# A change to a kernel

A Trainium2 kernel in raw Bass. Each change is traced through the code before it is run; then its result is given, and at the end why.

## The inputs

From the reference program:

~~~python
kernel_name = 'mk_decoder_postln_d2_seqx_r8_8e0897'
~~~

The reference program's inputs, by name, type and shape:

~~~text
x: float32 [4, 256, 256]
ctx_512: float32 [4, 512, 64]
L0_attn_Wq: float32 [256, 256]
L0_attn_Wk: float32 [256, 256]
L0_attn_Wv: float32 [256, 256]
L0_attn_Wo: float32 [256, 256]
L0_xattn_Wq: float32 [2048, 256]
L0_xattn_w_kc_q: float32 [16, 128, 192]
L0_xattn_w_kc_kv: float32 [16, 128, 64]
L0_xattn_W_qr: float32 [16, 192, 64]
L0_xattn_W_kr: float32 [16, 64, 64]
L0_xattn_Wo: float32 [256, 2048]
L0_ffn_gate_w: float32 [8, 256]
L0_ffn_w13: float32 [8, 512, 256]
L0_ffn_w2: float32 [8, 256, 256]
L0_ffn_sw1: float32 [256, 256]
L0_ffn_sw2: float32 [256, 256]
L0_ffn_sw3: float32 [256, 256]
L0_ffn_expert_bias: float32 [8]
L1_attn_w_qkv: float32 [768, 256]
L1_attn_q_norm_w: float32 [256]
L1_attn_k_norm_w: float32 [256]
L1_attn_w_o: float32 [256, 256]
L1_xattn_Wq: float32 [2048, 256]
L1_xattn_w_kc_q: float32 [16, 128, 192]
L1_xattn_w_kc_kv: float32 [16, 128, 64]
L1_xattn_W_qr: float32 [16, 192, 64]
L1_xattn_W_kr: float32 [16, 64, 64]
L1_xattn_Wo: float32 [256, 2048]
L1_ffn_gate_w: float32 [32, 256]
L1_ffn_Wg: float32 [32, 256, 96]
L1_ffn_Wu: float32 [32, 256, 96]
L1_ffn_Wd: float32 [32, 96, 256]
L1_ffn_cWg: float32 [16, 256, 128]
L1_ffn_cWu: float32 [16, 256, 128]
L1_ffn_cWd: float32 [16, 128, 256]
~~~

## The kernel

This version passes the check below. Parts that the changes do not touch are left out, as marked.

~~~python
from contextlib import ExitStack
import numpy as np
import concourse.bass as bass
from concourse import mybir
F32 = mybir.dt.float32
F32R = mybir.dt.float32r
BF16 = mybir.dt.bfloat16
I32 = mybir.dt.int32
U32 = mybir.dt.uint32
ALU = mybir.AluOpType
ACT = mybir.ActivationFunctionType
AX = mybir.AxisListType
P = 128
B, S, D = 4, 256, 256
NT = B * S // P
DC = D // P
L, DK = 512, 64
KC = L // P
H, K, DQ = 16, 128, 192
NPAIR = H // 2
UNITS = B * NPAIR * 2 * 2
# ... lines 22 to 35 left out
def program(nc, a, out):
    ctx = ExitStack()
    with ctx:
# ... lines 39 to 47 left out
        ps = [ctx.enter_context(nc.psum_tensor(f"ps{i}", [P, 512], F32)) for i in range(8)]
        def sem(name):
            return ctx.enter_context(nc.semaphore(name))
        def at(kb, n, dt=F32, pattern=None, **k):
            words = n if dt != BF16 else n // 2
            v = mem[:, int(kb * 256):int(kb * 256) + words]
            v = v if dt == F32 else v.bitcast(dt)
            return v.rearrange(pattern, **k) if pattern else v
# ... lines 56 to 58 left out
        ident = at(204, P)
        identb = at(204.5, P, BF16)
        small = at(17, 7 * 256)
        KV = at(24, B * KC * 2 * DK, pattern="p (n c d) -> p n c d", c=2, d=DK)
        KH, KL = ([rat(kb + 2 * b, L) for b in range(B)] for kb in (32, 192))
        QS = [rat(40 + 2 * h, B * S // 2) for h in range(H)]
        PW = at(72, NPAIR * D, pattern="p (g n) -> p g n", g=NPAIR)
        PR = [at(kb, L) for kb in (80, 82, 84, 86, 200, 202)]
        SB = [0, 1, 2, 7]
        CT = [at(kb, NPAIR * B * S, pattern="p (g s) -> p g s", g=NPAIR) for kb in (144, 136)]
        PT = [at(88 + 8 * i, 4 * 2 * S, pattern="p (k h s) -> p k h s", k=KC, h=2) for i in range(2)]
        AR = 104
# ... lines 71 to 77 left out
        ld = {}
        def load(eng, name, dst, src):
            ld[name] = sem("ld_" + name) if name not in ld else ld[name]
            eng.dma_start(dst, src).then_inc(ld[name], 16)
        def declare(*names):
            for n in names:
                ld[n] = sem("ld_" + n)
        declare("x", "xT", "a0qk", "a0v", "a0o", "kv", "ident", "x0fold", "x0proj")
# ... lines 86 to 90 left out
        def link(eng, s, key, ins):
            steps[key] += 1
            ins.then_inc(s, 1)
            eng.wait_ge(s, steps[key])
        a0_qk, a0_qk_ev, a0_v, a0_v_ev = sem("a0_qk"), sem("a0_qk_ev"), sem("a0_v"), sem("a0_v_ev")
# ... lines 96 to 102 stand in the diff
        x_pv, x_ctx = sem("context_psum"), sem("context_ready")
        s_out = sem("out_stored")
        raw_ld = [sem(f"raw_loaded{i}") for i in range(3)]
        q_a, q_c, q_d = sem("q_exponents"), sem("q_rounded"), sem("q_clipped")
        declare("sw", "route", "a1w", "a1tab", "a1n", "x1proj", "x1fold", "x1q", "x1tab")
# ... lines 108 to 139 left out
        A0 = [at(80 + 2 * i, DC * D, pattern="p (m f) -> p m f", m=DC) for i in range(2)]
        AT0 = [at(84 + 2 * i, DC * D, pattern="p (c e) -> p c e", c=DC) for i in range(2)]
        a0nm, a0sum, a0rec = (col(2 * B).rearrange("p (b m) -> p b m", m=2) for _ in range(3))
        SC0 = float(1.0 / np.sqrt(8))
        F0 = AR + 8
# ... lines 145 to 162 stand in the diff
        rnd_w = (at(136, 512), [at(138, 512, BF16), at(139, 512, BF16)])
        rnd_a = (at(80, 512), [at(82, 512, BF16), at(83, 512, BF16)])
        wq8 = at(112, NW8 * 512, BF16, "p (k n) -> p k n", k=NW8)
        w13T = at(136, DC * E0 * 2 * HID, BF16, "p (c n) -> p c n", c=DC)
        w2T = at(152, 2 * E0 * D, BF16, "p (c n) -> p c n", c=2)
# ... lines 168 to 208 left out
        wq_1 = at(136, H * D, pattern="p (h d) -> p h d", h=H)
        kcq_1 = at(152, H * DQ, pattern="p (h q) -> p h q", h=H)
        kckv_1 = at(164, H * DK, pattern="p (h d) -> p h d", h=H)
        wo_1 = at(168, H * D, pattern="p (h n) -> p h n", h=H)
        wqr_1 = at(184, H * DQ, pattern="p (h q) -> p h q", h=H)
        wkr_1 = at(196, H * DK, pattern="p (h d) -> p h d", h=H)
        W2 = at(104, 2 * NPAIR * 3 * DK, pattern="p (v g c d) -> p v g c d", v=2, g=NPAIR, c=3)
        AQ = at(168, DC * H * DQ, pattern="p (c n) -> p c n", c=DC)
        qtab = at(128, 2 * 3 * S, pattern="p (v c s) -> p v c s", v=2, c=3)
        QR = [at(80 + 12 * i, 3 * 2 * 512, pattern="p (c v s) -> p c v s", c=3, v=2) for i in range(2)]
        slots = nc.dram_tensor("slots", ((DUMMY + 1) * P, ROW), F32).ap()
        sums = [nc.dram_tensor(f"sums{i}", (B * S + P, D), F32).ap() for i in range(2)]
# ... lines 221 to 240 left out
        posf = at(59.5, NT * K1, pattern="p (t j) -> p t j", j=K1)
        pos = at(59.75, NT * K1).bitcast(I32).rearrange("p (t j) -> p t j", j=K1)
        counts, tiles_of, start_of, end_of, shift_of = (at(61 + 0.125 * i, 1) for i in range(5))
        from_start, from_end, inside = (at(62 + 0.25 * i, 64) for i in range(3))
        table = at(63, 4 * 64, pattern="p (k i) -> p k i", k=4)
# ... lines 246 to 251 stand in the diff
                return v.rearrange("(k p) d -> p k d", p=P)
            load(sp, "xT", XT, a["xT"])
            load(sp, "a0qk", wqk, a["a0_wqk"])
            load(sp, "a0v", wv0, a["a0_wv"])
            load(sp, "x", XW, a["x"])
            load(sp, "ident", ident, a["ident"])
# ... lines 258 to 264 stand in the diff
                load(sp, "x0proj", dst, a[name])
            load(sp, "route", gate0, a["f0_gate"])
            load(sp, "route", gate1, a["f1_gate"])
            load(sp, "route", iota, a["iota"])
            load(sp, "route", bias0, a["f0_bias"])
# ... lines 270 to 276 stand in the diff
                if k == 0:
                    sp.wait_ge(ld["route"], 80)
                    sp.dma_start(blocks_of(sums[0])[:, NT:NT + 1, :], empty_row[:, 0:D].unsqueeze(1)).then_inc(s_fill, 16)
                    sp.dma_start(blocks_of(sums[1]), empty_row[:, 0:D].unsqueeze(1).to_broadcast([P, NT + 1, D])).then_inc(s_fill, 16)
                b0, b1 = 11 * k, min(11 * k + 11, DUMMY + 1)
# ... lines 282 to 336 left out
        def _(pe):
            def keep_clock(count, bank, moving):
                for _ in range(count):
                    pe.matmul(bank, identb, moving, start=True, stop=True)
            def output_and_layernorm(n, product, router=None):
                last = n == SUBLAYERS - 1
                def transposes(t):
# ... lines 344 to 347 left out
                    for c in range(DC):
                        mm = pe.transpose(ps[4 + t % 2][:, c * P:(c + 1) * P], X[:, t, c * P:(c + 1) * P], ident)
                    mm.then_inc(xTp_ready, 1)
                def logits(t):
                    dst, gate, done, per = router
                    pe.wait_ge(xT_ready, NT * n + t + 1)
                    if t == 0:
                        pe.wait_ge(ld["route"], 80)
# ... lines 356 to 359 left out
                        mm.then_inc(done, 1)
                for t in range(NT):
                    g = NT * n + t
                    if g >= 2:
                        pe.wait_ge(y_added, g - 1)
# ... lines 365 to 370 stand in the diff
                    for t in range(NT - 2, NT + 1):
                        if t < NT:
                            transposes(t)
                        if router:
                            logits(t - 1)
            def channel_attention():
                pe.wait_ge(ld["xT"], 16)
                pe.wait_ge(ld["a0qk"], 16)
# ... lines 379 to 385 left out
                pe.wait_ge(ld["a0v"], 16)
# ... lines 387 to 403 left out
                def probs_transposed(b):
# ... lines 405 to 407 left out
                    for c in range(DC):
                        for m in range(DC):
                            mm = pe.transpose(ps[6 + b % 2][:, c * D + m * P:c * D + (m + 1) * P],
                                              A0[b % 2][:, m, c * P:(c + 1) * P], ident)
# ... lines 412 to 425 left out
                pe.wait_ge(ld["ident"], 16)
# ... lines 427 to 431 left out
            def channel_attention_out(t, bank):
                if t == 0:
                    pe.wait_ge(ld["a0o"], 16)
                pe.wait_ge(a0_o_ev, t // 2 + 1)
                for m in range(DC):
                    mm = pe.matmul(bank, oT0[:, m, t * P:(t + 1) * P], wo0[:, m, :], start=m == 0, stop=m == DC - 1)
                return mm
            def context_transposed(lay):
                pe.wait_ge(kv_rot, 2)
                for b in range(B):
                    if b >= 2:
                        pe.wait_ge(kvt_ev, B * lay + b - 1)
                    for k in range(KC):
# ... lines 445 to 484 stand in the diff
                    for p in range(2):
                        for hh in range(2):
                            h = 2 * (2 * g + p) + hh
                            mm = pe.matmul(dst[64 * hh:64 * hh + 64, p * D:(p + 1) * D], kckv[:, h, :], wo[:, h, :],
                                           start=True, stop=True)
                    mm.then_inc(fold_mm, 1)
# ... lines 491 to 497 stand in the diff
                        pe.wait_ge(x_qlo, k - 3)
                    elif half == 1:
                        pe.wait_ge(x_exp, UNITS // 2 - 3 + p)
                    for c in range(DC):
                        mm = pe.matmul(ps[SB[k % 4]][:, :], NW[:, c, p * P:(p + 1) * P],
                                       XT[:, c, half * 512:(half + 1) * 512], start=c == 0, stop=c == DC - 1)
                    mm.then_inc(x_q, 1)
            def turned_probs_wait(lay, j, eng=pe):
                if lay == 0:
                    eng.wait_ge(x_tev_a, j + 1)
                elif j % 2:
# ... lines 509 to 511 left out
            def cross_attention(lay, first, end):
                u0, g0 = UNITS * lay, UNITS // 4 * lay
                for i in range(first, end + 8):
                    if i < end:
                        if i % (UNITS // 2) == 0:
# ... lines 517 to 519 left out
                            pe.wait_ge(kvt_ev, B * lay + B)
                        g, qt, hh = i // 4, i // 2 % 2, i % 2
                        b, p = g // NPAIR, g % NPAIR
                        if i >= 4:
                            pe.wait_ge(x_exp, u0 + i - 3)
                        q = QS[2 * p + hh][:, (b % 2) * S + qt * P:(b % 2) * S + (qt + 1) * P]
# ... lines 526 to 528 left out
                    if first <= j < end:
# ... lines 530 to 532 left out
                        for k in range(KC):
                            mm = pe.transpose(ps[3 + j % 2][:, k * P:(k + 1) * P], PR[j % 6][:, k * P:(k + 1) * P], ident)
                        mm.then_inc(x_t, 1)
                    g, k = i // 4 - 2, i % 4
                    if first <= 4 * g:
                        b = g // NPAIR
# ... lines 539 to 543 left out
                        for hh in range(2):
                            mm = pe.matmul(ps[5 + g % 2][64 * hh:64 * hh + 64, 0:S], KV[:, b * KC + k, 0, :],
                                           PT[g % 2][:, k, hh, :], start=k == 0, stop=k == KC - 1)
                        if k == KC - 1:
                            mm.then_inc(x_pv, 1)
            def cross_attention_out(lay):
                def product(t, bank):
                    pe.wait_ge(x_ctx, UNITS // 4 * lay + (NPAIR if t < 2 else UNITS // 4))
                    for p in range(NPAIR):
                        mm = pe.matmul(bank, CT[lay][:, p, t * P:(t + 1) * P], PW[:, p, :], start=p == 0, stop=p == NPAIR - 1)
                    return mm
                return product
            def experts_layer0():
# ... lines 557 to 590 left out
                pe.wait_ge(ld["sw"], 48)
# ... lines 592 to 634 left out
            def experts_layer0_out(t, bank):
# ... lines 636 to 638 left out
                for c in range(2):
                    pe.matmul(bank, shT[:, c, t * P:(t + 1) * P], sw2T[:, c, :], start=c == 0, stop=False)
                for j in range(2):
                    for e in range(E0):
                        for c in range(2):
                            mm = pe.matmul(bank, HM[2 * (t // 4) + j][:, e, c, (t % 4) * P:(t % 4 + 1) * P],
                                           w2T[:, c, e * D:(e + 1) * D], start=False, stop=j == c == 1 and e == E0 - 1)
                return mm
            def window_attention():
                pe.wait_ge(ld["a1w"], 48)
                def transposes(t):
# ... lines 650 to 654 left out
                    for k, src in enumerate((SQ, SK)):
                        for c in range(8):
                            mm = pe.transpose(ps[4 + 2 * k + c // 4][:, (c % 4) * P:(c % 4 + 1) * P],
                                              src[t % 2][:, c * P:(c + 1) * P].bitcast(F32), ident)
# ... lines 659 to 676 left out
                for n in range(U1 + 6):
# ... lines 678 to 682 left out
                    if n < U1:
# ... lines 684 to 689 left out
                        rows = slice(64 * (i % 2), 64 * (i % 2) + 64)
# ... lines 691 to 703 left out
                    if 0 <= j < U1:
# ... lines 705 to 707 left out
                        for c in range(4):
                            mm = pe.transpose(ps[3 + j % 2][:, c * P:(c + 1) * P], pr1[j % 5][:, c * P:(c + 1) * P], ident)
# ... lines 710 to 726 left out
            def window_attention_out(t, bank):
                pe.wait_ge(a1_ao, 12 * (t // 2) + (12 if t % 2 else 4))
                for c in range(4):
                    mm = pe.matmul(bank, aT1[:, c, t * P:(t + 1) * P], wo1[c // 2][:, c % 2, :], start=c == 0, stop=c == 3)
                return mm
# ... lines 732 to 738 stand in the diff
                pe.wait_ge(a1_ao, U1)
                fold_outputs(bank, kckv_1, wo_1)
                pe.wait_ge(ld["x1fold"], 32)
                for g in range(NPAIR // 2):
                    for v in range(2):
                        dst, r = bank(), slice(64 * v, 64 * v + 64)
                        for p in range(2):
                            h = 2 * (2 * g + p)
                            o = 3 * DK * p
                            for c, hd, q0 in ((0, h, 0), (2, h + 1, 64)):
                                pe.matmul(dst[:, o + c * DK:o + (c + 1) * DK], wqr_1[r, hd, q0:q0 + P],
                                          wkr_1[r, hd, :], start=True, stop=True)
                            for vv in range(2):
                                rr, q0 = slice(64 * vv, 64 * vv + 64), 0 if v else P
                                mm = pe.matmul(dst[rr, o + DK:o + 2 * DK], wqr_1[rr, h + v, q0:q0 + 64],
                                               wkr_1[rr, h + v, :], start=True, stop=True)
                        mm.then_inc(fold_mm, 1)
                pe.wait_ge(ld["x1q"], 32)
                for h in range(H):
                    dst = bank()
                    for c in range(DC):
                        mm = pe.matmul(dst[:, c * DQ:(c + 1) * DQ], wq_1[:, h, c * P:(c + 1) * P], kcq_1[:, h, :],
                                       start=True, stop=True)
                    mm.then_inc(fold_mm, 1)
            def queries_layer1(half):
                def narrow(k):
                    p = k % NPAIR
# ... lines 766 to 768 left out
                    if k == NPAIR:
# ... lines 770 to 773 left out
                    dst, src = ps[4 + k % 2], QR[k % 2]
                    for v in range(2):
                        for hh, c in ((0, 0), (1, 2)):
                            pe.matmul(dst[64 * hh:64 * hh + 64, :], W2[:, v, p, c, :], src[:, c, v, :], start=v == 0, stop=False)
                    for hh in range(2):
                        mm = pe.matmul(dst[64 * hh:64 * hh + 64, :], W2[:, hh, p, 1, :], src[:, 1, hh, :], start=False, stop=True)
# ... lines 780 to 786 stand in the diff
                        q = 3 * k + ch
                        if q == 3:
                            pe.wait_ge(kvt_ev, 2 * B)
                        if q >= 4:
                            pe.wait_ge(x_rope, q - 3)
# ... lines 792 to 799 left out
                narrow((half + 1) * NPAIR - 1)
# ... lines 801 to 816 left out
            def experts_layer1():
                pe.wait_ge(e_tabs, 1)
                at_large, at_small = {}, {}
                def rows_turned(i):
# ... lines 821 to 823 left out
                    for c in range(DC):
                        mm = pe.transpose(ps[i % 2][:, c * P:(c + 1) * P], rows1[:, i % 8, c * P:(c + 1) * P], ident)
                    mm.then_inc(e_xt, 1)
                def gates(i):
# ... lines 828 to 832 left out
                    elif chunk < MIDDLE:
# ... lines 834 to 847 left out
                def acts_turned(i):
# ... lines 849 to 851 left out
                    pe.transpose(ps[4 + i % 2][0:I1, 0:P], ab1[:, i % 2, 0:I1], ident)
                    pe.transpose(ps[4 + i % 2][:, P:2 * P], ab1[:, i % 2, I1:I1 + IC1], ident).then_inc(e_t, 1)
# ... lines 854 to 861 left out
                for n in range(TILES + 2):
                    if n + 1 < TILES:
                        rows_turned(n + 1)
                    if n < TILES:
                        gates(n)
                    if 1 <= n <= TILES:
                        acts_turned(n - 1)
                    if n >= 2:
# ... lines 870 to 876 stand in the diff
            experts_layer0()
            output_and_layernorm(2, experts_layer0_out)
# ... lines 879 to 885 stand in the diff
                cross_attention(1, half * UNITS // 2, (half + 1) * UNITS // 2)
            output_and_layernorm(4, cross_attention_out(1), (lambda t: ps[RB[t // 2]][:, t % 2 * E1:(t % 2 + 1) * E1], gate1, e_log, 2))
            dispatch_layer1()
            experts_layer1()
        @block.vector
# ... lines 891 to 896 stand in the diff
                    dve.wait_ge(rstd_ready, g + 1)
                    dve.tensor_scalar(X[:, t, :], X[:, t, :], aggr[:, t, 0:1], rstd[:, t:t + 1],
                                      ALU.subtract, ALU.mult).then_inc(xn_ready, 1)
                for t in range(NT):
                    g = NT * n + t
                    if g == 0:
                        dve.wait_ge(ld["x"], 16)
                    dve.wait_ge(o_ready, g + 1)
                    dve.tensor_tensor(X[:, t, :], ps[2 + t % 2][:, 0:D], X[:, t, :], ALU.add).then_inc(y_added, 1)
                    dve.wait_ge(y_added, g + 1)
                    step(dve.bn_stats(stats, X[:, t, :]))
                    dve.bn_aggr(aggr[:, t, :], stats).then_inc(var_ready, 1)
# ... lines 909 to 914 stand in the diff
                    dve.wait_ge(a0_v, k + 1)
                    dve.tensor_copy(vT[:, k // 2, (k % 2) * 512:(k % 2 + 1) * 512], ps[2 + k % 2][:, :]).then_inc(a0_v_ev, 1)
                def neg_max(b):
                    dve.wait_ge(a0_s, b + 1)
                    sc = ps[4 + b % 2][:, :].rearrange("p (m f) -> p m f", m=DC)
# ... lines 920 to 933 left out
            def context_transposed(lay):
                for b in range(B):
# ... lines 936 to 939 left out
                    dve.tensor_tensor(KL[b], ps[6 + b % 2][:, :], KH[b].bitcast(F32), ALU.subtract).then_inc(kvt_ev, 1)
            def low_queries(k, bank):
                dve.wait_ge(x_qhi, k + 1)
                for hh in range(2):
                    r, o = slice(64 * hh, 64 * hh + 64), slice(64 - 64 * hh, 128 - 64 * hh)
# ... lines 945 to 968 stand in the diff
                    if lay == 0 and i % (UNITS // 2) == 0 and i < end:
                        for k in range(8 * (2 * i // UNITS), 8 * (2 * i // UNITS) + 8):
                            low_queries(k, SB[k % 4])
                    if i < end:
                        dve.wait_ge(x_s, u0 + i + 1)
# ... lines 974 to 995 left out
            def exponents(k, src, part=None):
                pw, st, hi, lo = blkP[k % 2], blkS[k % 2], blkC[k % 2], blkN[k % 2]
                ex = expo[k % 2]
                if part in (None, 0):
# ... lines 1000 to 1003 left out
                    step(dve.tensor_scalar(ex.bitcast(I32), src.bitcast(I32), 0x7F800000, None, ALU.bitwise_and))
                if part in (None, 1):
                    step(dve.tensor_reduce(pw, by_block(src), AX.X, ALU.max, apply_absolute_value=True))
# ... lines 1007 to 1021 left out
            def experts_layer0():
                dve.wait_ge(ld["route"], 80)
# ... lines 1024 to 1121 left out
            def window_attention():
                dve.wait_ge(ld["a1n"], 16)
                dve.wait_ge(ld["a1tab"], 32)
# ... lines 1125 to 1135 left out
                for t in range(NT + 2):
                    if t < NT:
# ... lines 1138 to 1147 left out
                        src = qh[t % 2].rearrange("p (h d) -> p h d", d=HD1)
                        rot = rb.rearrange("p (h d) -> p h d", d=HD1)
                        for lo, hi in ((0, hf), (hf, 0)):
                            last = dve.tensor_tensor(rot[:, :, lo:lo + hf], src[:, :, hi:hi + hf],
# ... lines 1152 to 1193 left out
            def fold_layer1():
                f = FOLDS0
                def copy(f, dst, src):
                    dve.wait_ge(fold_mm, f + 1)
                    dve.tensor_copy(dst, src).then_inc(fold_ev, 1)
                for g in range(NPAIR // 2):
                    copy(f, PW[:, 2 * g:2 * g + 2, :], ps[6 + f % 2][:, :].rearrange("p (a b) -> p a b", a=2))
                    f += 1
                for g in range(NPAIR // 2):
                    for v in range(2):
                        copy(f, W2[:, v, 2 * g:2 * g + 2, :, :].rearrange("p g c d -> p (g c d)"), ps[6 + f % 2][:, 0:6 * DK])
                        f += 1
                for h in range(H):
                    copy(f, AQ[:, :, h * DQ:(h + 1) * DQ], ps[6 + f % 2][:, 0:2 * DQ].rearrange("p (c q) -> p c q", c=DC))
                    f += 1
            def rotated_queries(half):
                dve.wait_ge(ld["x1tab"], 16)
                if half == 1:
                    dve.wait_ge(x_pv, UNITS // 4 + UNITS // 8)
                for k in range(half * NPAIR, (half + 1) * NPAIR):
                    if k >= 2:
                        dve.wait_ge(x_q2, k - 1)
                    for ch in range(3):
                        q = 3 * k + ch
                        dve.wait_ge(x_q1, q + 1)
                        bank = ps[SB[q % 4]]
                        for v in range(2):
                            if ch != 1:
                                last = dve.tensor_tensor(QR[k % 2][:, ch, v, :].rearrange("p (b s) -> p b s", b=2),
                                                         bank[:, :].rearrange("p (b s) -> p b s", b=2),
                                                         qtab[:, v, ch, :].unsqueeze(1).to_broadcast([P, 2, S]), ALU.mult)
                                continue
                            for hh in range(2):
                                r = slice(64 * hh, 64 * hh + 64)
                                last = dve.tensor_tensor(QR[k % 2][64 * v:64 * v + 64, 1, hh, :].rearrange("p (b s) -> p b s", b=2),
                                                         bank[r, :].rearrange("p (b s) -> p b s", b=2),
                                                         qtab[r, v, 1, :].unsqueeze(1).to_broadcast([64, 2, S]), ALU.mult)
                        last.then_inc(x_rope, 1)
                    if k % NPAIR:
                        low_queries(16 + k - 1, 4 + (k - 1) % 2)
                low_queries(16 + k, 4 + k % 2)
            def route_layer1(b):
                two = slice(2 * b, 2 * b + 2)
# ... lines 1237 to 1267 left out
            def tables_layer1():
                r = slice(0, E1)
# ... lines 1270 to 1288 left out
            def experts_layer1():
# ... lines 1290 to 1333 left out
                    step(dve.bn_stats(stats, X[:, t, :]))
                    dve.bn_aggr(aggr[:, t, :], stats).then_inc(var_ready, 1)
                    dve.wait_ge(var_ready, g + 1)
                    if t >= 1:
                        normalise(t - 1)
# ... lines 1339 to 1345 stand in the diff
            experts_layer0()
            output_and_layernorm(2)
            window_attention()
            output_and_layernorm(3)
            fold_layer1()
# ... lines 1351 to 1353 left out
                cross_attention(1, half * UNITS // 2, (half + 1) * UNITS // 2)
            output_and_layernorm(4)
            for b in range(B):
                route_layer1(b)
            tables_layer1()
# ... lines 1359 to 1368 stand in the diff
                                   ps[4 + t % 2][:, 0:D].rearrange("p (c s) -> p c s", c=DC), ACT.Copy)\
                       .then_inc(xT_ready, 1)
            def channel_attention():
                for t in range(NT):
                    act.wait_ge(a0_qk, t + 1)
                    act.activation(qk[:, t, :], ps[t % 2][:, :], ACT.Copy).then_inc(a0_qk_ev, 1)
# ... lines 1375 to 1384 left out
                for b in range(B):
# ... lines 1386 to 1388 left out
                    act.activation(oT0[:, :, b * S:(b + 1) * S],
                                   ps[b % 2][:, :].rearrange("p (m s) -> p m s", m=DC), ACT.Copy).then_inc(a0_o_ev, 1)
            def high_queries(k, bank):
                for hh in range(2):
                    r = slice(64 * hh, 64 * hh + 64)
                    last = act.activation(QS[2 * (k % NPAIR) + hh][r, :], ps[bank][r, :], ACT.Copy)
                last.then_inc(x_qhi, 1)
            def cross_attention(lay, first, end):
                u0, g0 = UNITS * lay, UNITS // 4 * lay
                for i in range(first, end + 9):
# ... lines 1399 to 1411 left out
                    if first <= j < end and (lay == 0 or j % 2 == 0):
# ... lines 1413 to 1416 left out
                        act.activation(PT[g % 2][:, :, j % 2, (j // 2 % 2) * P:(j // 2 % 2 + 1) * P],
                                       ps[3 + j % 2][:, :].rearrange("p (k s) -> p k s", k=KC), ACT.Copy)\
                           .then_inc(x_tev_a, 1)
                    g = i // 4 - 3
                    if i % 4 == 0 and first <= 4 * g:
                        b, p = g // NPAIR, g % NPAIR
                        act.wait_ge(x_pv, g0 + g + 1)
                        act.activation(CT[lay][:, p, b * S:(b + 1) * S], ps[5 + g % 2][:, 0:S], ACT.Copy).then_inc(x_ctx, 1)
            def experts_layer0():
                act.wait_ge(f_log, 1)
                act.activation(score0.rearrange("p t e -> p (t e)"), ps[0][:, 0:NT * E0], ACT.Sigmoid).then_inc(f_sig, 1)
                for f in range(NW8 // 2):
                    act.wait_ge(f_wt, f + 1)
                    dst = w13T[:, :, f * 512:(f + 1) * 512] if f < 8 else w2T[:, :, (f - 8) * 512:(f - 7) * 512]
                    act.activation(dst, ps[4 + f % 2][:, :].bitcast(BF16).rearrange("p (c n) -> p c n", c=DC), ACT.Copy)\
                       .then_inc(f_wt_ev, 1)
                for f in range(4 * E0):
                    act.wait_ge(f_mr, f + 1)
                    act.activation(mrow[:, f // 2, (f % 2) * 512:(f % 2 + 1) * 512], ps[4 + f % 2][:, :], ACT.Copy)\
                       .then_inc(f_mr_ev, 1)
                def turned(s, done, bank, ev):
                    act.wait_ge(done, s + 1)
                    act.activation(qT8[:, s, :, :], ps[bank + s % 2][:, :].bitcast(BF16).rearrange("p (c t) -> p c t", c=DC),
                                   ACT.Copy).then_inc(ev, 1)
# ... lines 1441 to 1465 left out
            def window_attention():
                def high_parts(t):
# ... lines 1468 to 1472 left out
                    for dst, o in ((q[:, :, :, 0, :], 0), (k[:, :, 0, :, :], D)):
                        src = qk1[t % 2][:, o:o + D].rearrange("p (h d) -> p h d", d=HD1).unsqueeze(2)
                        last = act.activation(dst, src.to_broadcast([P, NH1, 2, HD1]), ACT.Copy)
                    last.then_inc(a1_gh, 1)
                for t in range(NT + 2):
                    if t < NT:
# ... lines 1479 to 1483 left out
                        act.activation(V1[t][:, :, 0, :], ps[2 * (t % 2) + 1][:, 0:D].rearrange("p (h d) -> p h d", d=HD1), ACT.Copy)\
# ... lines 1485 to 1489 left out
                    if j >= 0:
                        act.wait_ge(a1_tp, j + 1)
                        for bank, dst, c in ((4, qS, 0), (5, qS, 4), (6, kS, 0)):
                            last = act.activation(dst[j // 2][:, c:c + 4, (j % 2) * P:(j % 2 + 1) * P],
                                                  ps[bank][:, :].rearrange("p (c s) -> p c s", c=4), ACT.Copy)
                        last.then_inc(a1_tev, 1)
                for n in range(U1 + 4):
# ... lines 1497 to 1510 left out
                    if 0 <= j < U1:
# ... lines 1512 to 1514 left out
                        act.activation(PTh[j % 3], ps[3 + j % 2][:, :], ACT.Copy).then_inc(a1_th, 1)
            def narrow_queries(half):
                for k in range(half * NPAIR, (half + 1) * NPAIR):
                    act.wait_ge(x_q2, k + 1)
                    high_queries(16 + k, 4 + k % 2)
            def experts_layer1():
                for b in range(B):
                    two = slice(2 * b, 2 * b + 2)
# ... lines 1523 to 1527 left out
                def rows_turned(i):
# ... lines 1529 to 1531 left out
                    act.activation(xT1[:, i % 2, :, :], ps[i % 2][:, 0:D].rearrange("p (c s) -> p c s", c=DC), ACT.Copy).then_inc(e_xte, 1)
                rows_turned(0)
                for n in range(TILES):
                    if n + 1 < TILES:
                        rows_turned(n + 1)
                    act.wait_ge(e_gu, n + 1)
                    if n >= 2:
# ... lines 1539 to 1544 stand in the diff
            experts_layer0()
            output_and_layernorm(2)
            window_attention()
            output_and_layernorm(3)
            for half in range(2):
# ... lines 1550 to 1554 left out
        def _(pool):
# ... lines 1556 to 1564 left out
            def rotate_context():
                pool.wait_ge(ld["kv"], 32)
# ... lines 1567 to 1570 left out
                hf = DK // 2
                pool.tensor_tensor(by_batch(KV[:, :, 0, :], 0, DK), by_batch(kvraw, 0, DK), table(0, 0, DK), ALU.mult)
                pool.tensor_tensor(by_batch(kvtmp, 0, hf), by_batch(kvraw, hf, DK), table(1, 0, hf), ALU.mult)
                step(pool.tensor_tensor(by_batch(kvtmp, hf, DK), by_batch(kvraw, 0, hf), table(1, hf, DK), ALU.mult))
# ... lines 1575 to 1586 left out
            def rounded(k, src, rnd, part=None):
# ... lines 1588 to 1591 left out
                if part in (None, 1):
                    step(pool.tensor_tensor(rnd[0], ex, src, ALU.add))
# ... lines 1594 to 1602 left out
            def window_attention():
                pool.wait_ge(o_ready, 3 * NT)
                pool.wait_ge(ld["a1tab"], 32)
# ... lines 1606 to 1649 left out
            pool.wait_ge(ld["ident"], 16)
            pool.tensor_copy(identb, ident).then_inc(s_identb, 1)
# ... lines 1652 to 1663 left out
def layouts(i):
    f = np.float32
    def rows(w, n=P):
        w = np.asarray(w)
        return np.ascontiguousarray(w.reshape(w.shape[0] // n, n, w.shape[1]).transpose(1, 0, 2))
    def T(w):
        return np.asarray(w).T
# ... lines 1671 to 1678 left out
    x = np.asarray(i["x"]).reshape(B * S, D)
# ... lines 1680 to 1684 left out
    o["a0_wqk"] = rows(np.concatenate([np.asarray(i["L0_attn_Wq"]), np.asarray(i["L0_attn_Wk"])], 1))
    o["a0_wv"] = rows(i["L0_attn_Wv"])
    o["a0_wo"] = rows(i["L0_attn_Wo"])
    o["ident"] = np.eye(P, dtype=f)
    o["kv"] = rows(np.asarray(i["ctx_512"]).reshape(B * L, DK))
    s, c = rope(L, DK, True)
    sg = np.concatenate([-s[:, :DK // 2], s[:, DK // 2:]], 1)
    o["kvtab"] = np.ascontiguousarray(np.stack([c, sg], 0).reshape(2, KC, P, DK).transpose(2, 0, 1, 3))
    def heads(w):
        return np.ascontiguousarray(np.asarray(w).transpose(1, 0, 2))
# ... lines 1695 to 1702 stand in the diff
        return np.ascontiguousarray(np.broadcast_to(np.asarray(v), (P,) + np.asarray(v).shape))
    o["f0_gate"], o["f1_gate"] = rows(T(i["L0_ffn_gate_w"])), rows(T(i["L1_ffn_gate_w"]))
    o["iota"] = over(np.arange(E1, dtype=f))
    o["f0_bias"] = over(i["L0_ffn_expert_bias"])
    o["f0_sw1"], o["f0_sw3"], o["f0_sw2"] = (rows(T(i[f"L0_ffn_sw{k}"])) for k in (1, 3, 2))
    w = np.concatenate([np.asarray(i["L0_ffn_w13"]).reshape(-1, D), np.asarray(i["L0_ffn_w2"]).reshape(-1, D)])
    o["f0_w"] = np.ascontiguousarray(w.reshape(-1, 2, P, D).transpose(2, 0, 1, 3)).reshape(P, -1, 2 * D)
    o["a1_wqkv"] = rows(T(i["L1_attn_w_qkv"]))
    w = T(i["L1_attn_w_o"]).reshape(4, 4, 1, HD1, D)
    o["a1_wo"] = np.ascontiguousarray(np.broadcast_to(w, (4, 4, 2, HD1, D)).reshape(4, P, D).transpose(1, 0, 2))
    o["a1_norm"] = over(np.stack([np.asarray(i["L1_attn_q_norm_w"]), np.asarray(i["L1_attn_k_norm_w"])]))
    s, c = rope(S, HD1, False)
    o["a1_rope"] = np.ascontiguousarray(np.stack([np.concatenate([c, c], 1), np.concatenate([-s, s], 1)])
# ... lines 1716 to 1718 left out
    o["a1_mask"] = np.ascontiguousarray(np.concatenate([m[:P, :P], m[P:, :]], 1))
    o["x1_wq"] = heads(np.asarray(i["L1_xattn_Wq"]).reshape(H, K, D))
    o["x1_kcq"] = heads(i["L1_xattn_w_kc_q"])
    wqr = np.asarray(i["L1_xattn_W_qr"]).transpose(2, 0, 1)
    o["x1_wqr"] = np.ascontiguousarray(np.concatenate([wqr, np.roll(wqr, -DQ // 2, axis=2)]))
    wkr = np.asarray(i["L1_xattn_W_kr"]).transpose(2, 0, 1)
    o["x1_wkr"] = np.ascontiguousarray(np.concatenate([wkr, wkr]))
    o["x1_kckv"] = heads(i["L1_xattn_w_kc_kv"])
    o["x1_wo"] = heads(T(i["L1_xattn_Wo"]).reshape(H, K, D))
    s, c = rope(S, DQ, True)
    s, hf = s.T, DQ // 2
    turned = np.concatenate([s[hf:], -s[:hf]])
    o["x1_tab"] = np.ascontiguousarray(np.stack([np.tile(c.T, (2, 1)), np.tile(turned, (2, 1))])
                                       .reshape(2, 3, P, S).transpose(2, 0, 1, 3))
    def chunks(g, u, d):
        g, u, d = (np.asarray(v) for v in (g, u, d))
        e, _, n = g.shape
# ... lines 1736 to 1738 left out
        return np.concatenate([up, down], 2)
    large = chunks(i["L1_ffn_Wg"], i["L1_ffn_Wu"], i["L1_ffn_Wd"])
    small = chunks(i["L1_ffn_cWg"], i["L1_ffn_cWu"], i["L1_ffn_cWd"])
    o["f1_w"] = np.ascontiguousarray(np.concatenate([large[0::2], large[1::2], small], 2))
# ... lines 1743 to 1745 left out
    cst[:, 272:336] = np.ascontiguousarray(np.where(k[:, None] < k[None, :], 0x3F80, 0).astype(np.uint16)).view(f)
# ... lines 1747 to 1757 left out
def kernel(**inputs):
# ... lines 1759 to 1762 left out
    for name, v in layouts(inputs).items():
        arrays[f"in_{name}_dram"] = v
        args[name] = nc.dram_tensor(f"in_{name}_dram", v.shape, mybir.dt.from_np(v.dtype), kind="ExternalInput").ap()
# ... lines 1766 to 1769 left out
    return np.ascontiguousarray(got.transpose(1, 0, 2)).reshape(B, S, D)
~~~

## The check

Each version is built for the chip and then run in the instruction-level simulator with its race detector on. The run must end, and the outputs must be finite and agree with the reference within bounds. A version can fail by a data race, a semaphore race, a deadlock, NaN or inf, wrong values, a read of memory that it has not written, or a refusal by the build. The simulator fills memory that was never written with NaN and refuses most reads of bytes that still belong to an earlier tile.

## Change 1, to the kernel above

~~~diff
--- before.py
+++ after.py
@@ -96,7 +96,7 @@
         a0_s, a0_max, a0_exp, a0_nrm = sem("a0_scores"), sem("a0_max"), sem("a0_exp"), sem("a0_normed")
         a0_t, a0_t_ev, a0_av, a0_o_ev = sem("a0_probsT"), sem("a0_probsT_ev"), sem("a0_av"), sem("a0_out_ev")
         kv_rot, kvt_mm, kvt_hi, kvt_ev = sem("kv_rotated"), sem("kvT_psum"), sem("kvT_high"), sem("kvT_ready")
-        fold_mm, fold_ev = sem("fold_psum"), sem("fold_ready")
+        fold_mm, fold_ev, fold_ev_a = sem("fold_psum"), sem("fold_ready"), sem("fold_ready_odd")
         x_q, x_qhi, x_qlo, x_rope = sem("q_psum"), sem("q_high"), sem("q_low"), sem("q_rotated")
         x_s, x_max, x_exp, x_nrm = sem("scores"), sem("neg_max"), sem("probs"), sem("probs_normed")
         x_rec, x_t, x_tev_a, x_tev_d = sem("sum_recip"), sem("probsT_psum"), sem("probsT_even"), sem("probsT_odd")
@@ -145,18 +145,20 @@
         wq_0 = at(F0, H * D, pattern="p (h d) -> p h d", h=H)
         kcqa_0 = at(F0 + 16, H * K, pattern="p (h k) -> p h k", h=H)
         kcqb_0 = at(F0 + 24, H * K, pattern="p (h k) -> p h k", h=H)
-        wqr_0 = at(F0 + 32, H * DQ, pattern="p (h q) -> p h q", h=H)
-        wkr_0 = at(F0 + 44, H * DK, pattern="p (h d) -> p h d", h=H)
+        wqr_0 = at(F0 + 32, NPAIR * DQ, pattern="p (g q) -> p g q", g=NPAIR)
+        wkr_0 = at(F0 + 44, NPAIR * DK, pattern="p (g d) -> p g d", g=NPAIR)
         kckv_0 = at(F0 + 48, H * DK, pattern="p (h d) -> p h d", h=H)
         wo_0 = at(F0 + 52, H * D, pattern="p (h n) -> p h n", h=H)
         NW = at(F0 + 68, DC * H * DK, pattern="p (c n) -> p c n", c=DC)
         T1a = at(88, H * DK, pattern="p (h d) -> p h d", h=H)
         T1b = at(92, H * DK, pattern="p (h d) -> p h d", h=H)
         T2 = at(96, H * DK, pattern="p (h d) -> p h d", h=H)
+        T2T = at(80, NPAIR * K, pattern="p (g k) -> p g k", g=NPAIR)
+        NWT = at(40, NPAIR * D, pattern="p (g n) -> p g n", g=NPAIR)
         kvraw = at(AR + 88, B * KC * DK, pattern="p (n d) -> p n d", d=DK)
         kvtmp = at(AR + 92, B * KC * DK, pattern="p (n d) -> p n d", d=DK)
         kvtab = at(100, 2 * KC * DK, pattern="p (a k d) -> p a k d", a=2, k=KC)
-        FOLDS0, FOLDS1 = 14, 28
+        FOLDS0, FOLDS1 = 20, 28
         NW8 = 24
         rawq = [at(104, 512), at(106, 512), at(140, 512)]
         expo = [at(108, 512), at(110, 512)]
@@ -246,6 +248,22 @@
         R = [at(kb, NT * D, pattern="p (t d) -> p t d", t=NT) for kb in (48, 56)]
         RB = [6, 7, 0, 1]
         block = ctx.enter_context(nc.Block())
+        def folded(k, copy):
+            src = ps[6 + k % 2]
+            if k < 2:
+                return copy(T1a[:, k::2, :], src[:, :].rearrange("p (h d) -> p h d", d=DK))
+            if k < 4:
+                return copy(T1b[0:64, k - 2::2, :], src[0:64, :].rearrange("p (h d) -> p h d", d=DK))
+            if k < 6:
+                return copy(T2T[:, 4 * (k - 4):4 * (k - 4) + 4, :], src[:, :].rearrange("p (g k) -> p g k", k=K))
+            if k < 8:
+                return copy(T2[:, 8 * (k - 6):8 * (k - 6) + 8, :], src[:, :].rearrange("p (h d) -> p h d", d=DK))
+            if k < 12:
+                return copy(NWT[:, 2 * (k - 8):2 * (k - 8) + 2, :], src[:, :].rearrange("p (g n) -> p g n", g=2))
+            if k < 16:
+                return copy(NW[:, :, (k - 12) * D:(k - 11) * D].rearrange("p c (g n) -> p g c n", g=2),
+                            src[:, :].rearrange("p (g c n) -> p g c n", g=2, c=DC))
+            return copy(PW[:, 2 * (k - 16):2 * (k - 16) + 2, :], src[:, :].rearrange("p (g n) -> p g n", g=2))
         @block.sync
         def _(sp):
             def blocks_of(v):
@@ -258,7 +276,7 @@
             load(sp, "kv", kvraw, a["kv"])
             load(sp, "kv", kvtab, a["kvtab"])
             load(sp, "a0o", wo0, a["a0_wo"])
-            for dst, name in ((wqr_0[0:64], "x0_wqr"), (wkr_0[0:64], "x0_wkr"), (kcqa_0, "x0_kcqa"),
+            for dst, name in ((wqr_0, "x0_wqr"), (wkr_0, "x0_wkr"), (kcqa_0, "x0_kcqa"),
                               (kcqb_0[0:64], "x0_kcqb"), (wq_0, "x0_wq")):
                 load(sp, "x0fold", dst, a[name])
             for dst, name in ((kckv_0, "x0_kckv"), (wo_0, "x0_wo")):
@@ -270,7 +288,8 @@
             load(sp, "route", cst, a["f1_cst"])
             for k in range(NW8):
                 if k == 0:
-                    sp.wait_ge(fold_ev, FOLDS0)
+                    sp.wait_ge(fold_ev, FOLDS0 // 2)
+                    sp.wait_ge(fold_ev_a, FOLDS0 // 2)
                 if k >= 3:
                     sp.wait_ge(q_c, k - 2)
                 sp.dma_start(rawq[k % 3], a["f0_w"][:, k, :]).then_inc(raw_ld[k % 3], 16)
@@ -365,6 +384,9 @@
                     product(t, ps[2 + t % 2][:, 0:D]).then_inc(o_ready, 1)
                     if t >= 2 and not last:
                         transposes(t - 2)
+                    if n == 0:
+                        fold_layer0(4 + 2 * t)
+                        fold_layer0(5 + 2 * t)
                     if t >= 3 and router:
                         logits(t - 3)
                 if not last:
@@ -445,40 +467,60 @@
                         mm = pe.transpose(ps[6 + b % 2][:, k * P:(k + 1) * P],
                                           KV[:, b * KC + k, :, :].rearrange("p c d -> p (c d)"), ident)
                     mm.then_inc(kvt_mm, 1)
-            def fold_layer0():
-                f = [0]
-                def bank():
-                    if f[0] >= 2:
-                        pe.wait_ge(fold_ev, f[0] - 1)
-                    f[0] += 1
-                    return ps[6 + (f[0] - 1) % 2]
-                pe.wait_ge(ld["x0fold"], 16 * 5)
-                pe.wait_ge(kvt_ev, B)
-                for q0, n in ((0, P), (P, DQ - P)):
-                    for g in range(2):
-                        dst = bank()
-                        for h in range(8 * g, 8 * g + 8):
-                            mm = pe.matmul(dst[0:n, (h % 8) * DK:(h % 8 + 1) * DK], wqr_0[0:64, h, q0:q0 + n],
-                                           wkr_0[0:64, h, :], start=True, stop=True)
-                        mm.then_inc(fold_mm, 1)
-                for g in range(2):
-                    dst = bank()
-                    pe.wait_ge(fold_ev, 4)
-                    for h in range(8 * g, 8 * g + 8):
-                        o = dst[:, (h % 8) * DK:(h % 8 + 1) * DK]
-                        pe.matmul(o, kcqa_0[:, h, :], T1a[:, h, :], start=True, stop=False)
-                        mm = pe.matmul(o, kcqb_0[0:64, h, :], T1b[0:64, h, :], start=False, stop=True)
-                    mm.then_inc(fold_mm, 1)
-                for c in range(DC):
-                    for g in range(2):
-                        dst = bank()
-                        pe.wait_ge(fold_ev, 6)
-                        for h in range(8 * g, 8 * g + 8):
-                            mm = pe.matmul(dst[:, (h % 8) * DK:(h % 8 + 1) * DK], wq_0[:, h, c * P:(c + 1) * P],
-                                           T2[:, h, :], start=True, stop=True)
-                        mm.then_inc(fold_mm, 1)
-                pe.wait_ge(ld["x0proj"], 32)
-                fold_outputs(bank, kckv_0, wo_0)
+            def fold_start(k):
+                if k == 0:
+                    pe.wait_ge(ld["x0fold"], 16 * 5)
+                    pe.wait_ge(kvt_ev, B)
+                else:
+                    pe.wait_ge(fold_ev, k // 2)
+                    pe.wait_ge(fold_ev_a, k // 2)
+                q0, n = ((0, P), (P, DQ - P))[k // 2]
+                for p in range(NPAIR):
+                    for hh in range(2):
+                        r = slice(64 * hh, 64 * hh + 64)
+                        mm = pe.matmul(ps[6 + hh][0:n, p * DK:(p + 1) * DK], wqr_0[r, p, q0:q0 + n], wkr_0[r, p, :], start=True, stop=True)
+                        if p == NPAIR - 1:
+                            mm.then_inc(fold_mm, 1)
+            def fold_layer0(k):
+                dst = ps[6 + k % 2]
+                turn = fold_ev_a if k % 2 else fold_ev
+                if k >= 2:
+                    pe.wait_ge(turn, k // 2)
+                if k == 4:
+                    pe.wait_ge(fold_ev, 2)
+                    pe.wait_ge(fold_ev_a, 2)
+                if k == 16:
+                    pe.wait_ge(ld["x0proj"], 32)
+                if k < 6:
+                    for p in range(4 * (k - 4), 4 * (k - 4) + 4):
+                        o = slice((p % 4) * K, (p % 4 + 1) * K)
+                        for hh in range(2):
+                            pe.matmul(dst[64 * hh:64 * hh + 64, o], T1a[:, 2 * p + hh, :], kcqa_0[:, 2 * p + hh, :], start=True, stop=False)
+                        for hh in range(2):
+                            mm = pe.matmul(dst[64 * hh:64 * hh + 64, o], T1b[0:64, 2 * p + hh, :], kcqb_0[0:64, 2 * p + hh, :],
+                                           start=False, stop=True)
+                elif k < 8:
+                    pe.wait_ge(turn, 3)
+                    for p in range(4 * (k - 6), 4 * (k - 6) + 4):
+                        mm = pe.transpose(dst[:, (p % 4) * P:(p % 4 + 1) * P], T2T[:, p, :], ident)
+                elif k < 12:
+                    pe.wait_ge(fold_ev if k < 10 else fold_ev_a, 4)
+                    for p in (2 * (k - 8), 2 * (k - 8) + 1):
+                        for hh in range(2):
+                            mm = pe.matmul(dst[64 * hh:64 * hh + 64, (p % 2) * D:(p % 2 + 1) * D], T2[:, 2 * p + hh, :],
+                                           wq_0[:, 2 * p + hh, :], start=True, stop=True)
+                elif k < 16:
+                    pe.wait_ge(turn, (k - 4) // 2 + 1)
+                    for p in (2 * (k - 12), 2 * (k - 12) + 1):
+                        for c in range(DC):
+                            mm = pe.transpose(dst[:, (p % 2) * D + c * P:(p % 2) * D + (c + 1) * P], NWT[:, p, c * P:(c + 1) * P], ident)
+                else:
+                    for p in range(2):
+                        for hh in range(2):
+                            h = 2 * (2 * (k - 16) + p) + hh
+                            mm = pe.matmul(dst[64 * hh:64 * hh + 64, p * D:(p + 1) * D], kckv_0[:, h, :], wo_0[:, h, :],
+                                           start=True, stop=True)
+                mm.then_inc(fold_mm, 1)
             def fold_outputs(bank, kckv, wo):
                 for g in range(NPAIR // 2):
                     dst = bank()
@@ -491,7 +533,8 @@
             def queries_layer0(half):
                 pe.wait_ge(xT_ready, 4 * half + 4)
                 if half == 0:
-                    pe.wait_ge(fold_ev, FOLDS0)
+                    pe.wait_ge(fold_ev, FOLDS0 // 2)
+                    pe.wait_ge(fold_ev_a, FOLDS0 // 2)
                 for p in range(NPAIR):
                     k = half * NPAIR + p
                     if p >= 4:
@@ -732,7 +775,7 @@
             def fold_layer1():
                 f = [FOLDS0]
                 def bank():
-                    pe.wait_ge(fold_ev, f[0] - 1)
+                    pe.wait_ge(fold_ev, f[0] - 1 - FOLDS0 // 2)
                     f[0] += 1
                     return ps[6 + (f[0] - 1) % 2]
                 pe.wait_ge(ld["x1proj"], 32)
@@ -780,7 +823,7 @@
                     mm.then_inc(x_q2, 1)
                 pe.wait_ge(xT_ready, 3 * NT + 4 * half + 4)
                 if half == 0:
-                    pe.wait_ge(fold_ev, FOLDS0 + FOLDS1)
+                    pe.wait_ge(fold_ev, FOLDS0 // 2 + FOLDS1)
                 for k in range(half * NPAIR, (half + 1) * NPAIR):
                     p = k % NPAIR
                     for ch in range(3):
@@ -870,7 +913,8 @@
                         down(n - 2)
             channel_attention()
             context_transposed(0)
-            fold_layer0()
+            for k in (0, 2):
+                fold_start(k)
             output_and_layernorm(0, channel_attention_out)
             cross_attention(0, 0, UNITS)
             output_and_layernorm(1, cross_attention_out(0), (lambda t: ps[0][:, t * E0:(t + 1) * E0], gate0, f_log, NT))
@@ -879,7 +923,7 @@
             window_attention()
             output_and_layernorm(3, window_attention_out)
             fold_layer1()
-            pe.wait_ge(fold_ev, FOLDS0 + FOLDS1)
+            pe.wait_ge(fold_ev, FOLDS0 // 2 + FOLDS1)
             context_transposed(1)
             for half in range(2):
                 queries_layer1(half)
@@ -891,6 +935,9 @@
         def _(dve):
             def step(ins):
                 link(dve, dve_step, "dve", ins)
+            def fold_copied(k):
+                dve.wait_ge(fold_mm, k + 1)
+                folded(k, dve.tensor_copy).then_inc(fold_ev, 1)
             def output_and_layernorm(n):
                 def normalise(t):
                     g = NT * n + t
@@ -909,6 +956,8 @@
                     dve.wait_ge(var_ready, g + 1)
                     if t >= 1:
                         normalise(t - 1)
+                    if n == 0:
+                        fold_copied(4 + 2 * t)
                 normalise(NT - 1)
             def channel_attention():
                 for k in range(4):
@@ -945,24 +994,6 @@
                     q = QS[2 * (k % NPAIR) + hh]
                     last = dve.tensor_tensor(q[o, :], ps[bank][r, :], q[r, :].bitcast(F32), ALU.subtract)
                 last.then_inc(x_qlo, 1)
-            def fold_layer0():
-                f = [0]
-                def copy(dst, parts=P):
-                    dve.wait_ge(fold_mm, f[0] + 1)
-                    dve.tensor_copy(dst, ps[6 + f[0] % 2][0:parts, :].rearrange("p (a b) -> p a b", b=dst.shape[2]))\
-                       .then_inc(fold_ev, 1)
-                    f[0] += 1
-                for g in range(2):
-                    copy(T1a[:, 8 * g:8 * g + 8, :])
-                for g in range(2):
-                    copy(T1b[0:64, 8 * g:8 * g + 8, :], 64)
-                for g in range(2):
-                    copy(T2[:, 8 * g:8 * g + 8, :])
-                for c in range(DC):
-                    for g in range(2):
-                        copy(NW[:, c, g * 512:(g + 1) * 512].rearrange("p (a b) -> p a b", b=DK))
-                for g in range(NPAIR // 2):
-                    copy(PW[:, 2 * g:2 * g + 2, :])
             def cross_attention(lay, first, end):
                 u0, g0 = UNITS * lay, UNITS // 4 * lay
                 for i in range(first, end + 4):
@@ -1339,7 +1370,8 @@
                 normalise(NT - 1)
             channel_attention()
             context_transposed(0)
-            fold_layer0()
+            for k in (0, 2):
+                fold_copied(k)
             output_and_layernorm(0)
             cross_attention(0, 0, UNITS)
             output_and_layernorm(1)
@@ -1359,10 +1391,17 @@
             experts_layer1()
         @block.scalar
         def _(act):
+            def fold_copied(k):
+                act.wait_ge(fold_mm, k + 1)
+                folded(k, lambda dst, src: act.activation(dst, src, ACT.Copy)).then_inc(fold_ev_a, 1)
             def output_and_layernorm(n):
                 if n == SUBLAYERS - 1:
                     return
-                for t in range(NT):
+                for t in range(-2 if n == 0 else 0, NT):
+                    if n == 0 and t + 2 < NT:
+                        fold_copied(5 + 2 * (t + 2))
+                    if t < 0:
+                        continue
                     g = NT * n + t
                     act.wait_ge(xTp_ready, g + 1)
                     act.activation(XT[:, :, t * P:(t + 1) * P],
@@ -1539,6 +1578,8 @@
                         act.wait_ge(e_a, n - 1)
                     act.activation(sg1[:, n % 2, 0:I1 + IC1], ps[2 + n % 2][:, 0:I1 + IC1], ACT.Silu).then_inc(e_silu, 1)
             channel_attention()
+            for k in (1, 3):
+                fold_copied(k)
             output_and_layernorm(0)
             cross_attention(0, 0, UNITS)
             output_and_layernorm(1)
@@ -1695,8 +1736,10 @@
     o["x0_wq"] = heads(np.asarray(i["L0_xattn_Wq"]).reshape(H, K, D))
     kcq = np.asarray(i["L0_xattn_w_kc_q"]).transpose(2, 0, 1)
     o["x0_kcqa"], o["x0_kcqb"] = np.ascontiguousarray(kcq[:P]), np.ascontiguousarray(kcq[P:])
-    o["x0_wqr"] = np.ascontiguousarray(np.asarray(i["L0_xattn_W_qr"]).transpose(2, 0, 1))
-    o["x0_wkr"] = np.ascontiguousarray(np.asarray(i["L0_xattn_W_kr"]).transpose(2, 0, 1))
+    def stacked(w):
+        w = np.asarray(w).transpose(2, 0, 1)
+        return np.ascontiguousarray(np.concatenate([w[:, 0::2], w[:, 1::2]]))
+    o["x0_wqr"], o["x0_wkr"] = stacked(i["L0_xattn_W_qr"]), stacked(i["L0_xattn_W_kr"])
     o["x0_kckv"] = heads(i["L0_xattn_w_kc_kv"])
     o["x0_wo"] = heads(T(i["L0_xattn_Wo"]).reshape(H, K, D))
     def over(v):
~~~

### Trace

1. The diff, in order.
- Semaphore `fold_ev_a` is added.
- `wqr_0`/`wkr_0` become pair-stacked `[128, 8, 192]` and `[128, 8, 64]`. `T2T` (KiB 80) and `NWT` (KiB 40) are new. `FOLDS0` goes from 14 to 20.
- `folded(k, copy)` maps fold k to its destination from `ps[6 + k % 2]`.
- SP loads all 128 partitions of the two weights. The `rawq` gate waits on two semaphores.
- PE: `fold_layer0(4+2t)` and `fold_layer0(5+2t)` run inside sublayer 0's loop. `fold_start(0)` and `fold_start(2)` run before it. The query and layer 1 thresholds are renumbered.
- DVE copies even folds and ACT odd ones, partly inside `output_and_layernorm(0)`.
- Host: `stacked` puts even heads above odd heads.

2. Is the start fold right? `w[:, 0::2]` fills partitions 0-63 and `w[:, 1::2]` partitions 64-127, so pair p at rows 64hh holds head 2p+hh. `fold_start(0)` writes `ps[6 + hh][0:128, p*64:...]`. `folded(0)` copies to `T1a[:, 0::2, :]` and `folded(1)` to `T1a[:, 1::2, :]`, eight heads of 64 columns each. For k=2, n is 64 and both copies name only partitions 0-63 of `T1b` and the bank. The two row tiles write different banks, which meets the Trainium skill's PSUM page: row tiles must not share a bank at one time.

3. Are the later products the old ones? Old T2 was `kcqa.T @ T1a + kcqb.T @ T1b`. The new one is the transpose, `T1a.T @ kcqa + T1b.T @ kcqb`, 64 rows by 128 columns per head. Folds 4 and 5 cover pairs 0-3 and 4-7. Transposing `T2T[:, p, :]` gives K rows by (hh, d) columns, so fold 6 fills T2 heads 0-7 and fold 7 heads 8-15. Folds 8-11 give (hh d) × n. Folds 12-15 transpose each 128-column c block. The source layout (g c n) lands at NW column `(k-12)*256 + g*128`, which is head-major as before. PW pairs are `2(k-16)` and the next. Shapes agree: 4·128, 2·256 and 2·2·128 each make 512.

4. Does an accumulation lose a partial sum? For pair p the order is start hh=0, start hh=1, add hh=0, add hh=1. The starts clear bank × quadrants 0-1 and 2-3 respectively, so neither clears the other's bits. The next pair's start comes after both groups have ended. Closed by the per-quadrant zero region in the Trainium skill's PSUM page.

5. Data waits. DVE's n-th `fold_ev` is copy 2(n-1), and ACT's n-th is copy 2n-1.
- k=4 waits `fold_ev`≥2 and `fold_ev_a`≥2: T1a and T1b are complete. k=5 follows it.
- k=6 needs 3 on DVE, copy 4, pairs 0-3. k=7 needs 3 on ACT, copy 5.
- k=8 and 9 need `fold_ev`≥4, copy 6, heads 0-7. k=10 and 11 need `fold_ev_a`≥4, copy 7.
- k=12 has turn≥6, which includes copy 8. k=13 has 6 on ACT, including copy 9. k=15 has 7, including copy 11.
- Bank reuse is turn≥k//2: at k=18 that is 9, copy 16, the bank's previous tenant.
Each semaphore has one incrementing engine, so no count can be met by another's increment.

6. Does interleaving close a cycle?
- t=0: PE needs copies 0-3, which precede the loops on DVE and ACT. It issues folds 4 and 5.
- DVE at t=0 uses o_ready 1, then copies 4. ACT takes 5 and 7 before its first transpose copy, so PE's t=1 folds 6 and 7 proceed.
- t=2: PE needs `y_added` 1, transposes tile 0 after DVE's t=1 normalise, then folds 8 and 9. ACT copies 9 before tile 0's XT copy; fold 9 does not need that XT copy.
- t=4: transposing tile 2 into the bank of tile 0 needs tile 0's XT copy, which follows fold 9 from t=2.
- t=7: fold 19 needs ACT copy 17, at ACT's t=4, after tile 3's XT copy. Tile 3 was transposed at PE's t=5 and fold 17 at t=6. Copy 19 is ACT's t=5, and ACT still has tiles 5, 6 and 7 after it.
- DVE's t=7 ends with copy 18 and then normalises tile 7. PE's fold 18 waits copy 16 only, and PE transposes tile 7 after the loop.
No wait points to something its own producer must follow.

7. Bank conflicts. The sublayer's products use banks 2 and 3 and its transposes 4 and 5; folds use 6 and 7. Layer 0 passes no router, so `logits` does not run. Queries reuse bank 7 (`SB[3]`) only after both semaphores reach 10, so copies 18 and 19 are finished. `context_transposed` used 6 and 7 earlier, closed by `kvt_ev`≥B.

8. Memory of the new names. `T2T` is 8·128 words, KiB 80-84, exactly `A0`. Copy 4 waits `fold_mm`≥5, and PE's `A0` transposes precede that in its queue, where matmuls complete in order; they had themselves waited for the `A0` data. `PR` takes 80 only after PE's queries, hence after the folds. `NWT` is 2048 words, KiB 40-48, the later `QS[0..3]`. QS is written after queries, after both semaphores reach 10, but the reads of `NWT` end at fold 15, so that end closes. What held 40-48 before? The placements of `qk`, `vT`, `oT0` and `wo0` are left out. A `qk` or `vT` there is dead by then; an `oT0` there would still be read for t up to 7. This cannot be settled from the printed lines.

9. DVE and ACT write interleaved columns of T1a and NW unordered. The elements are disjoint: even against odd heads, and NW columns 0-255 against 256-511 in both c rows. PT already has ACT and DVE writing interleaved h planes in layer 1. ACT and DVE may both read PSUM, and banks 6 and 7 are separate.

10. Layer 1 counts. DVE starts at f=20, waiting `fold_mm`≥21; parity stays even, as with 14. PE's first `bank()` waits 20-1-10=9, satisfied at 10. f=22 waits 11, DVE's copy of f=20, the bank's previous tenant. The end is 10+28=38 where printed. SP's gate of 10 and 10 is reachable, and comes later than before relative to the output products, so `rawq` at 104 overwrites no weight that a fold still reads. Unprinted waits on `fold_ev` cannot be examined.

11. Operand legality: fp32 transposes use fp32 `ident`, waited for in channel attention. Output bases are 0 and 64, and N is at most 256. The NW copy has three free dims, as existing ACT copies in window attention do.

12. No printed line yields a fault. The riskiest new access is `NWT` at KiB 40 while `channel_attention_out` still reads `oT0`; against earlier reads by PE it is closed by `dve.wait_ge(fold_mm, k + 1)` and its ACT twin, but `oT0`'s own place is unseen. The forecast is a pass, with a data race as the residual risk.

Verdict before the run: it passes the check (chance of passing: 80 in 100).

### Result

The version passed the check. It also gave the right result on a Trainium2 chip.

## Why change 1 passed

A near version failed with a data race:

~~~text
PsumBankConflict: PSUM bank conflict (core 0): PE WRITE(ps6) and the earlier PE WRITE(ps6) both use PSUM bank 6, partitions 0-31, and nothing orders them: the earlier instruction is PE instruction #89 and engine PE is only synchronized with PE instructions through #88. PSUM collision: two Tensor Engine matmuls from different row tiles (stationary operands at SBUF partitions 0 and 64, tiling mode 64x128) write the same PSUM bank quadrant (partitions 0-127 and 0-127) without ordering. The PE array runs different row tiles of one tiling mode concurrently; on trn2 this is NRT error 1004 (PSUM_COLLISION) at 4 or more fp32 columns per matmul and silently wrong sums at 1-2 columns.
[cut]
~~~

From that version to this one (the hunks that bear on the fault; one other is left out):

~~~diff
--- before.py
+++ after.py
@@ -252,7 +252,7 @@
             src = ps[6 + k % 2]
             if k < 2:
-                return copy(T1a[:, 8 * k:8 * k + 8, :], src[:, :].rearrange("p (h d) -> p h d", d=DK))
+                return copy(T1a[:, k::2, :], src[:, :].rearrange("p (h d) -> p h d", d=DK))
             if k < 4:
-                return copy(T1b[0:64, 8 * (k - 2):8 * (k - 2) + 8, :], src[0:64, :].rearrange("p (h d) -> p h d", d=DK))
+                return copy(T1b[0:64, k - 2::2, :], src[0:64, :].rearrange("p (h d) -> p h d", d=DK))
             if k < 6:
                 return copy(T2T[:, 4 * (k - 4):4 * (k - 4) + 4, :], src[:, :].rearrange("p (g k) -> p g k", k=K))
@@ -468,4 +468,18 @@
                                           KV[:, b * KC + k, :, :].rearrange("p c d -> p (c d)"), ident)
                     mm.then_inc(kvt_mm, 1)
+            def fold_start(k):
+                if k == 0:
+                    pe.wait_ge(ld["x0fold"], 16 * 5)
+                    pe.wait_ge(kvt_ev, B)
+                else:
+                    pe.wait_ge(fold_ev, k // 2)
+                    pe.wait_ge(fold_ev_a, k // 2)
+                q0, n = ((0, P), (P, DQ - P))[k // 2]
+                for p in range(NPAIR):
+                    for hh in range(2):
+                        r = slice(64 * hh, 64 * hh + 64)
+                        mm = pe.matmul(ps[6 + hh][0:n, p * DK:(p + 1) * DK], wqr_0[r, p, q0:q0 + n], wkr_0[r, p, :], start=True, stop=True)
+                        if p == NPAIR - 1:
+                            mm.then_inc(fold_mm, 1)
             def fold_layer0(k):
                 dst = ps[6 + k % 2]
@@ -481,11 +492,5 @@
                 if k == 16:
                     pe.wait_ge(ld["x0proj"], 32)
-                if k < 4:
-                    q0, n = ((0, P), (P, DQ - P))[k // 2]
-                    for h in range(8 * (k % 2), 8 * (k % 2) + 8):
-                        r = slice(64 * (h % 2), 64 * (h % 2) + 64)
-                        mm = pe.matmul(dst[0:n, (h % 8) * DK:(h % 8 + 1) * DK], wqr_0[r, h // 2, q0:q0 + n], wkr_0[r, h // 2, :],
-                                       start=True, stop=True)
-                elif k < 6:
+                if k < 6:
                     for p in range(4 * (k - 4), 4 * (k - 4) + 4):
                         o = slice((p % 4) * K, (p % 4 + 1) * K)
@@ -909,6 +914,6 @@
             channel_attention()
             context_transposed(0)
-            for k in range(4):
-                fold_layer0(k)
+            for k in (0, 2):
+                fold_start(k)
             output_and_layernorm(0, channel_attention_out)
             cross_attention(0, 0, UNITS)
~~~

The likeliest break is the new pair stacking: `wqr_0[r, p, ...]` and `wkr_0[r, p, :]` with `r = slice(64 * hh, 64 * hh + 64)` put even heads on row tile 0 and odd heads on row tile 64.

The deciding rule is the PSUM skill page's: different row tiles must not write one bank × quadrant at the same time. The message agrees.

The near version looped over eight consecutive heads with `r = slice(64 * (h % 2), ...)` and wrote all of them to one `dst`. Neighbouring matmuls therefore came from row tiles 0 and 64 into the same bank. The message reports exactly that: ps6, "stationary operands at SBUF partitions 0 and 64", partitions 0-127, with nothing ordering the pair: the earlier write is PE instruction #89, and PE is synchronized only through #88.

`pe.matmul(ps[6 + hh][0:n, p * DK:(p + 1) * DK], ...)` gives each row tile its own bank, so no such pair shares one. Each bank then holds one head parity, which is why `folded` writes `T1a[:, k::2, :]` and `T1b[0:64, k - 2::2, :]`. Before `fold_start(2)` reuses the banks, `pe.wait_ge(fold_ev, 1)` and `pe.wait_ge(fold_ev_a, 1)` (`k // 2` at k=2) cover copies 0 and 1.

In the later folds the even and odd copies follow separate semaphores, and each threshold recounts correctly. The kernel before the change took every head from `wqr_0[0:64, h, ...]`, a single row tile.

The trace in hindsight. The forecast was right. Step 2 decided it: it saw that the row tiles at `hh` 0 and 1 go to `ps[6 + hh]`, and cited the page's rule.

No step's conclusion is false. Step 7's "Layer 0 passes no router" holds for sublayer 0, which is the one the folds share: `output_and_layernorm(1, cross_attention_out(0), ...)` does pass one, after the folds.

Recounted and holding: copy 8 as the fifth `fold_ev`, copy 17 at ACT's t=4, fold 19 at PE's t=7, and a final `fold_ev` of 38.

Step 8 left open what `oT0` occupies while `NWT` is written at KiB 40, since that placement is left out. The run reported no race and the values were right, on the chip too. Step 8 could not close this from the printed lines. Step 10 set aside any unprinted waits on `fold_ev`; no failure came from them.

To carry over. When a weight is restacked so that consecutive matmuls take their operands from partitions 0 and 64, check that the two row tiles do not write one PSUM bank × quadrant at the same time, then that the evacuation copy follows the new head order in each bank.
